# A change to a kernel

A Trainium2 kernel in raw Bass. Each change is traced through the code before it is run; then its result is given, and at the end why.

## The inputs

The reference program's inputs, by name, type and shape:

~~~text
x: float32 [4, 256, 128]
ctx_1024: float32 [4, 512, 128]
mask_Bx1xSxS2_ik1: int32 [4, 1, 256, 512]
L0_xattn_W_out: float32 [128, 128]
L0_xattn_b_out: float32 [128]
L0_ffn_gate_w: float32 [8, 128]
L0_ffn_gate_bias: float32 [8]
L0_ffn_w1: float32 [8, 256, 128]
L0_ffn_w2: float32 [8, 128, 256]
L0_ffn_w3: float32 [8, 256, 128]
L0_ffn_sw1: float32 [256, 128]
L0_ffn_sw2: float32 [128, 256]
L0_ffn_sw3: float32 [256, 128]
~~~

## The kernel

This version passes the check below. Parts that the changes do not touch are left out, as marked.

~~~python
from contextlib import ExitStack
import numpy as np
import concourse.bass as bass
from concourse import mybir
F32 = mybir.dt.float32
BF16 = mybir.dt.bfloat16
I32 = mybir.dt.int32
U32 = mybir.dt.uint32
F32R = mybir.dt.float32r
ALU = mybir.AluOpType
ACT = mybir.ActivationFunctionType
AX = mybir.AxisListType
P = 128
B, SQ, D, SK = 4, 256, 128, 512
HEADS, DH = 16, 8
GH = 4
GROUPS = HEADS // GH
STEPS = B * GROUPS
KT = SK // P
QT = SQ // P
TOK = B * SQ
TT = TOK // P
E, INTER, TOPK = 8, 256, 2
MT = INTER // P
HALF = 512
NHALF = TOK // HALF
HT = HALF // P
EPS = 1e-5
MASKED = -99957650920014020608.0
SCALE = 1.0 / float(np.sqrt(DH))
LOWEST = -3.0e38
MINUS_ONES = 0xBF80BF80
K_PARTS = [0, 0, 0, 1, 1, 2]
Q_PARTS = [0, 1, 2, 0, 1, 0]
SLOTS = len(K_PARTS)
SHIFT_ROW = 64
SUM_ROW = DH
C_ID, C_LT = 0, P
C_W = P + E * E
W_SLOTS = 5
UNITS = ([(e, 0) for e in range(W_SLOTS)] + [(e, 1) for e in range(1, W_SLOTS)]
         + [(e, h) for e in range(W_SLOTS, E + 1) for h in range(NHALF)] + [(0, 1)])
LAST = len(UNITS) - 1
CUT = LAST - 1
LAG = 2
def routed(v):
    return sum(e > 0 for e, _ in UNITS[:v])
def split_behind(v):
    e = W_SLOTS + (v - W_SLOTS - LAG) // 2
    return e if v >= W_SLOTS + LAG and (v - W_SLOTS - LAG) % 2 == 0 and e <= E else None
def gated(v, m=MT - 1):
    return v + 1 if v < CUT else CUT + MT * (v - CUT) + m + 1
def slot(e):
    return 1 + (e - 1) % (W_SLOTS - 1) if e else 0
def last_unit(e):
    return max(v for v, (f, _) in enumerate(UNITS) if f == e)
def half_units(h):
    return [v for v, (_, g) in enumerate(UNITS) if g == h]
def build(nc, xT, ctxT, ctx, mask, wo, bo, gateT, gbias, ffn, cst, outT, comb):
    with ExitStack() as st:
        def sb(name, shape, dt=F32):
            return st.enter_context(nc.sbuf_tensor(name, shape, dt))
        def sem(name):
            return st.enter_context(nc.semaphore(name))
        def sems(name, n=2):
            return [sem(f"{name}{i}") for i in range(n)]
        cs = sb("cs", [P, C_W])
        ident = cs[:, C_ID:C_ID + P]
        mean_w = sb("mean_w", [P, P])[:]
        ones = sb("ones", [P, P])[:]
        lower = cs[:, C_LT:C_LT + E * E]
# ... lines 72 to 75 left out
        mask_i = sb("mask_i", [P, 2 * QT, SK], I32)
        mask_b = sb("mask_b", [P, B * QT, SK], BF16)
        wo_sb = sb("wo_sb", [P, D])
        bo_sb = sb("bo_sb", [P, 1])
# ... lines 80 to 82 left out
        q_part = sb("q_part", [P, 3, SQ], BF16)
        k_rest = sb("k_rest", [P, SK])
        q_rest = sb("q_rest", [P, SQ])
        k_st = [sb(f"k_st{i}", [P, HEADS, SK], BF16) for i in range(2)]
        q_st = [sb(f"q_st{i}", [P, HEADS, SQ], BF16) for i in range(2)]
        v_st = sb("v_st", [P, GROUPS, KT, GH, 32])
        junk = sb("junk", [P, QT, SK], BF16)
# ... lines 90 to 98 left out
        dif = [sb(f"dif{i}", [P, SQ]) for i in range(2)]
# ... lines 100 to 104 left out
        qn = sb("qn", [P, SQ])
        x1 = sb("x1", [P, TOK])
# ... lines 107 to 117 left out
        cwT = sb("cwT", [E * HT, P])
        w_raw = [sb(f"w_raw{i}", [P, 3 * INTER]) for i in range(2)]
        w_p = [[sb(f"w_p{i}_{r}", [P, 3 * INTER], F32R)[:] for r in range(2)] for i in range(W_SLOTS - 2)]
        words = k_st[0][:].rearrange("p h k -> p (h k)").bitcast(F32R)
        w_p += [[words[:, 3 * INTER * (2 * i + r):3 * INTER * (2 * i + r + 1)] for r in range(2)] for i in range(2)]
        g_p = [[sb(f"g_p{i}_{r}", [P, MT, HALF], F32R) for r in range(2)] for i in range(2)]
        def reuse(i):
            return prob[0][:, i].rearrange("p j q -> p (j q)")
        sil = [reuse(0), reuse(1)]
        gat = [reuse(2), reuse(3)]
        cb = [prob[1][:, i, 0:HALF // SQ].rearrange("p j q -> p (j q)") for i in range(3)]
        ps = st.enter_context(nc.psum_tensor("ps", [P, 8, 512], F32))
        MAXB, PVB, MISC = 4, 6, 7
        H3 = [2, 4]
        def H1(v):
            return 0 if v else MAXB
        YB = 6
        cst_in, x0_in, x_in, k0_in, k_in, v_in, m0_in, m_in, wo_in, gate_in = [
            sem(n) for n in "cst_in x0_in x_in k0_in k_in v_in m0_in m_in wo_in gate_in".split()]
        k_stacked, q_stacked, shift_in = sems("k_stacked"), sems("q_stacked"), sems("shift_in")
        stack_zero, ones_ok = sems("stack_zero"), sems("ones_ok")
        consts_ok = sem("consts_ok")
        identb_ok, v_placed, v_zero, mask_ok = sem("identb_ok"), sem("v_placed"), sem("v_zero"), sem("mask_ok")
        kp_chain, kp_ok, qp_chain, qp_ok = sem("kp_chain"), sem("kp_ok"), sem("qp_chain"), sem("qp_ok")
        max_scored, max_taken = sem("max_scored"), sem("max_taken")
        sp_chain, sp_ok, srow_ok = sem("sp_chain"), sem("sp_ok"), sem("srow_ok")
        scored, exp_ok = sem("scored"), sem("exp_ok")
        pv_ok, pv_copied, pvt_ok, rsum_ok, on_ok = sem("pv_ok"), sem("pv_copied"), sem("pvt_ok"), sem("rsum_ok"), sem("on_ok")
        misc_written, oT_ok, x1_ok = sem("misc_written"), sem("oT_ok"), sem("x1_ok")
        dif_ok, sq_ok, var_ok = sems("dif_ok"), sems("sq_ok"), sems("var_ok")
        rstd_ok, diag_ok, norm_ok = sems("rstd_ok"), sems("diag_ok"), sems("norm_ok")
        xh_ok, xl_ok = sem("xh_ok"), sem("xl_ok")
        lg_ok, r_chain, ex_in, ex_ok, cw_ok, cwT_ok = (
# ... lines 151 to 156 left out
        gat_ok, gh_ok, gl0_ok, gl_ok, y_ok, ot_ok, out_done = (
            sem("gat_ok"), sem("gh_ok"), sem("gl0_ok"), sem("gl_ok"), sem("y_ok"), sem("ot_ok"), sem("out_done"))
        def low_ready(v, m=MT - 1):
            return (gl_ok, gated(v, m) - 1) if v else (gl0_ok, 1)
        def misc_ops(n, u, place):
# ... lines 162 to 180 left out
        VALUES_AT = {0: (0, 1), 1: (2, 3)}
        TURN_AT = 3
        SPLIT_AT = [(4, 1), (5, 0), (9, 0), (13, 0), (14, 1)]
# ... lines 184 to 188 left out
        misc_at = {op: i for i, op in enumerate(misc_all)}
        block = st.enter_context(nc.Block())
        @block.sync
        def _(sp):
            sp.dma_start(xt[:, 0:SQ], xT[:, 0:SQ]).then_inc(x0_in, 16)
            sp.dma_start(cs[:], cst).then_inc(cst_in, 16)
            sp.dma_start(mask_i[:, 0:QT, :], mask[0:SQ].rearrange("(t p) k -> p t k", p=P)).then_inc(m0_in, 16)
            def stack(b):
                i = b % 2
                if b >= 2:
                    sp.wait_ge(scored, KT * GROUPS * (b - 1))
                else:
                    sp.wait_ge(stack_zero[i], 2)
                for parts, st, part_of, stacked, chain, done in (
                        (K_PARTS, k_st[i], k_part, k_stacked[i], kp_chain, kp_ok),
                        (Q_PARTS, q_st[i], q_part, q_stacked[i], qp_chain, qp_ok)):
                    for part, ready in enumerate([(chain, 3 * b + 1), (chain, 3 * b + 3), (done, b + 1)]):
                        sp.wait_ge(*ready)
                        for s in range(SLOTS):
                            if parts[s] == part:
                                sp.dma_start(st[DH * s:DH * s + DH, :, :], part_of[:, part, :]).then_inc(stacked, 16)
            stack(0)
            sp.dma_start(xt[:, SQ:], xT[:, SQ:]).then_inc(x_in, 16)
            sp.dma_start(mask_i[:, QT:, :], mask[SQ:2 * SQ].rearrange("(t p) k -> p t k", p=P)).then_inc(m_in, 16)
            for e in range(2):
                sp.dma_start(w_raw[e][:], ffn[e]).then_inc(w_in[e], 16)
            for b in range(1, B):
                stack(b)
                if b + 1 < B:
                    sp.wait_ge(mask_ok, b)
                    i = (b + 1) % 2
                    sp.dma_start(mask_i[:, QT * i:QT * (i + 1), :],
                                 mask[SQ * (b + 1):SQ * (b + 2)].rearrange("(t p) k -> p t k", p=P)
                                 ).then_inc((m0_in, m_in)[i], 16)
            def load_w(e):
                sp.wait_ge(wl_ok, e - 1)
                sp.dma_start(w_raw[e % 2][:], ffn[e]).then_inc(w_in[e % 2], 16)
            def load_cb(v):
                e, h = UNITS[v]
                k = routed(v)
                if k >= 3:
                    sp.wait_ge(scaled_ok, k - 2)
                sp.dma_start(cb[k % 3], comb[e - 1:e, HALF * h:HALF * (h + 1)].broadcast_to([P, HALF])
                             ).then_inc(cb_in[k % 3], 16)
            def store_comb(h):
                sp.wait_ge(cwT_ok, h + 1)
                sp.dma_start(comb[:, HALF * h:HALF * (h + 1)].rearrange("e (t p) -> e t p", p=P), cwT[:]
                             ).then_inc(comb_out, 16)
                sp.wait_ge(comb_out, 16 * (h + 1))
            for e in range(2, W_SLOTS):
                load_w(e)
            store_comb(0)
            load_w(W_SLOTS)
            sp.wait_ge(pv_ok, STEPS)
            for v in range(1, W_SLOTS):
                load_cb(v)
            store_comb(1)
            for v in range(W_SLOTS, LAST):
                load_cb(v)
                if split_behind(v) and split_behind(v) < E:
                    load_w(split_behind(v) + 1)
            for h in range(NHALF):
                sp.wait_ge(ot_ok, h + 1)
                sp.dma_start(outT[:, h * HALF:(h + 1) * HALF], x1[:, h * HALF:(h + 1) * HALF]).then_inc(out_done, 16)
            sp.wait_ge(out_done, 16 * NHALF)
        @block.scalar
        def _(act):
            act.dma_start(kT[:, 0, :], ctxT[0]).then_inc(k0_in, 16)
            def square(i, b):
                act.wait_ge(dif_ok[i], b + 1)
                nc.scalar.activation(sq[i][:], dif[i][:], ACT.Square).then_inc(sq_ok[i], 1)
            square(0, 0)
            for first in (x0_in, cst_in, k0_in, m0_in):
                act.wait_ge(first, 16)
            act.dma_start(vN[:], ctx.rearrange("(t p) d -> p t d", p=P)).then_inc(v_in, 16)
            act.dma_start(kT[:, 1:, :], ctxT[1:].rearrange("b d k -> d b k")).then_inc(k_in, 16)
            act.dma_start(wo_sb[:], wo).then_inc(wo_in, 16)
# ... lines 266 to 268 left out
            def shift_row(n):
                b, g = divmod(n, GROUPS)
                act.wait_ge(misc_written, misc_at["shift", n] + 1)
                if n >= 2:
                    act.wait_ge(shift_in[n % 2], 16 * (n // 2))
                nc.scalar.copy(s_row[:, n % 2, :], ps[0:3 * GH, MISC, 0:SQ // 2].bitcast(BF16)).then_inc(srow_ok, 1)
                act.wait_ge(srow_ok, n + 1)
                if g == 0 and b >= 2:
                    act.wait_ge(scored, KT * GROUPS * (b - 1))
                if n == 0:
# ... lines 279 to 283 left out
            def pv_copy(n):
                act.wait_ge(pv_ok, n + 1)
                if n:
                    act.wait_ge(pvt_ok, n)
                nc.scalar.copy(pv_sb[:], ps[:, PVB, 0:SQ]).then_inc(pv_copied, 1)
            def oT_copy(b):
                act.wait_ge(misc_written, misc_at["oT", b] + 1)
                nc.scalar.copy(oT[:], ps[:, MISC, 0:SQ]).then_inc(oT_ok, 1)
            def cwT_copy(h):
                act.wait_ge(misc_written, misc_at["cwT", h] + 1)
                if h:
                    act.wait_ge(comb_out, 16 * h)
                nc.scalar.copy(cwT[:], ps[0:E * HT, MISC, 0:P]).then_inc(cwT_ok, 1)
            def route_exp(h):
                act.wait_ge(ex_in, h + 1)
                nc.scalar.activation(ex[:], ex[:], ACT.Exp).then_inc(ex_ok, 1)
            def x_high(b):
                act.wait_ge(norm_ok[1], b + 1)
                c = slice(SQ * b, SQ * (b + 1))
                nc.scalar.copy(xn2_p[0][:, c], xn2[:, c]).then_inc(xh_ok, 1)
            def w_high(e):
                act.wait_ge(w_in[e % 2], 16 * (e // 2 + 1))
                if e == 3:
                    act.wait_ge(scored, KT * GROUPS * (B - 1))
                if e >= W_SLOTS:
                    act.wait_ge(y_ok, last_unit(e - W_SLOTS + 1) + 1)
                nc.scalar.copy(w_p[slot(e)][0], w_raw[e % 2][:]).then_inc(wh_ok, 1)
            def misc_use(what, i):
                if what == "shift":
                    shift_row(i)
                if what == "mean1":
                    square(0, i)
                if what == "mean2":
                    square(1, i)
                if what == "oT":
                    oT_copy(i)
                if what == "cwT":
                    cwT_copy(i)
# ... lines 322 to 342 left out
            def silu(v):
                act.wait_ge(h1_ok, v + 1)
                if v >= 2:
                    act.wait_ge(gat_ok, v - 1)
                nc.scalar.activation(sil[v % 2], ps[:, H1(v):H1(v) + MT, :].rearrange("p m t -> p (m t)"),
                                     ACT.Silu).then_inc(sil_ok, 1)
            def gate_high(v):
                act.wait_ge(gat_ok, v + 1)
                if v >= 2:
                    act.wait_ge(y_ok, v - 1)
                nc.scalar.copy(g_p[v % 2][0][:].rearrange("p m t -> p (m t)"), gat[v % 2]).then_inc(gh_ok, 1)
            pv_copy(STEPS - 1)
            silu(0)
# ... lines 356 to 367 left out
            cwT_copy(1)
            for v in range(5, LAST):
                silu(v)
                gate_high(v - 1)
                if split_behind(v):
                    w_high(split_behind(v))
            def gate_high_tile(v, m):
                act.wait_ge(gat_ok, gated(v, m))
                if m == 0:
                    act.wait_ge(y_ok, v - 1)
                nc.scalar.copy(g_p[v % 2][0][:, m, :], gat[v % 2][:, HALF * m:HALF * (m + 1)]).then_inc(gh_ok, 1)
            for m in range(MT):
                gate_high_tile(CUT, m)
            for m in range(MT):
                act.wait_ge(h1_ok, LAST + m + 1)
                nc.scalar.activation(sil[LAST % 2][:, HALF * m:HALF * (m + 1)], ps[:, m, :], ACT.Silu).then_inc(sil_ok, 1)
            for m in range(MT):
                gate_high_tile(LAST, m)
        @block.gpsimd
        def _(pool):
            G = nc.gpsimd
            G.memset(mhalf[:], -0.5).then_inc(v_zero, 1)
            G.memset(k_st[0][:].bitcast(U32), 0).then_inc(stack_zero[0], 1)
            pool.wait_ge(stack_zero[0], 2)
            G.memset(k_st[0][SHIFT_ROW:SHIFT_ROW + 3, :, :].bitcast(U32), MINUS_ONES).then_inc(ones_ok[0], 1)
            pool.wait_ge(ones_ok[0], 1)
            pool.wait_ge(v_zero, 1)
            def power(i, b):
                pool.wait_ge(var_ok[i], b + 1)
                G.tensor_tensor(rstd[i][:], vareps[i][:], mhalf[:], ALU.pow).then_inc(rstd_ok[i], 1)
            def split_q(b):
                pool.wait_ge(norm_ok[0], b + 1)
                pool.wait_ge(q_stacked[(b - 1) % 2], 16 * SLOTS * ((b - 1) // 2 + 1))
                G.tensor_copy(q_part[:, 0, :], qn[:]).then_inc(qp_chain, 1)
                pool.wait_ge(qp_chain, 3 * b + 1)
                G.tensor_tensor(q_rest[:], qn[:], q_part[:, 0, :], ALU.subtract).then_inc(qp_chain, 1)
                pool.wait_ge(qp_chain, 3 * b + 2)
                G.tensor_copy(q_part[:, 1, :], q_rest[:]).then_inc(qp_chain, 1)
                pool.wait_ge(qp_chain, 3 * b + 3)
                G.tensor_tensor(q_part[:, 2, :], q_rest[:], q_part[:, 1, :], ALU.subtract).then_inc(qp_ok, 1)
            def split_k(b):
                pool.wait_ge(k_stacked[(b - 1) % 2], 16 * SLOTS * ((b - 1) // 2 + 1))
                G.tensor_copy(k_part[:, 0, :], kT[:, b, :]).then_inc(kp_chain, 1)
                pool.wait_ge(kp_chain, 3 * b + 1)
                G.tensor_tensor(k_rest[:], kT[:, b, :], k_part[:, 0, :], ALU.subtract).then_inc(kp_chain, 1)
                pool.wait_ge(kp_chain, 3 * b + 2)
                G.tensor_copy(k_part[:, 1, :], k_rest[:]).then_inc(kp_chain, 1)
                pool.wait_ge(kp_chain, 3 * b + 3)
                G.tensor_tensor(k_part[:, 2, :], k_rest[:], k_part[:, 1, :], ALU.subtract).then_inc(kp_ok, 1)
            def shift_parts(n):
                i = n % 2
                pool.wait_ge(max_taken, QT * GH * (n + 1))
                if n >= 2:
                    pool.wait_ge(srow_ok, n - 1)
# ... lines 422 to 429 left out
            def place_v(n):
                b, g = divmod(n, GROUPS)
                if n >= GROUPS:
                    pool.wait_ge(pv_ok, n - GROUPS + 1)
                G.tensor_copy(
                    v_st[:, g, :, :, 0:DH],
                    vN[:, KT * b:KT * b + KT, GH * DH * g:GH * DH * (g + 1)].rearrange("p t (j d) -> p t j d", d=DH)
                ).then_inc(v_placed, 1)
            def split_x(b):
                pool.wait_ge(norm_ok[1], b + 1)
                c = slice(SQ * b, SQ * (b + 1))
                G.tensor_copy(xn2_p[0][:, c], xn2[:, c]).then_inc(xh_ok, 1)
                pool.wait_ge(xh_ok, b + 1)
                G.tensor_tensor(xn2_p[1][:, c], xn2[:, c], xn2_p[0][:, c].bitcast(F32), ALU.subtract).then_inc(xl_ok, 1)
            def w_low(e):
                pool.wait_ge(wh_ok, e + 1)
                i = slot(e)
                G.tensor_tensor(w_p[i][1], w_raw[e % 2][:], w_p[i][0].bitcast(F32), ALU.subtract).then_inc(wl_ok, 1)
            power(0, 0)
            G.memset(v_st[:], 0.0).then_inc(v_zero, 1)
            pool.wait_ge(v_zero, 2)
            G.memset(v_st[:, :, :, :, SUM_ROW:SUM_ROW + 1], 1.0).then_inc(v_zero, 1)
            G.memset(k_st[1][:].bitcast(U32), 0).then_inc(stack_zero[1], 1)
            pool.wait_ge(stack_zero[1], 2)
            G.memset(k_st[1][SHIFT_ROW:SHIFT_ROW + 3, :, :].bitcast(U32), MINUS_ONES).then_inc(ones_ok[1], 1)
            pool.wait_ge(ones_ok[1], 1)
            pool.wait_ge(v_zero, 3)
            shift_parts(0)
            power(0, 1)
            shift_parts(1)
            pool.wait_ge(v_in, 16)
            place_v(0)
# ... lines 462 to 464 left out
            for n in range(STEPS):
                b, g = divmod(n, GROUPS)
                for u in range(KT):
                    for what, i in misc_ops(n, u, "a"):
# ... lines 469 to 485 left out
            def scale(v):
                k = routed(v)
                pool.wait_ge(cb_in[k % 3], 16 * (k // 3 + 1))
                pool.wait_ge(sil_ok, v + 1)
                s = sil[v % 2].rearrange("p (m t) -> p m t", m=MT)
                G.tensor_tensor(s, s, cb[k % 3].unsqueeze(1).broadcast_to([P, MT, HALF]), ALU.mult
                                ).then_inc(scaled_ok, 1)
# ... lines 493 to 495 left out
            G.tensor_tensor(g_p[0][1][:].rearrange("p m t -> p (m t)"), gat[0],
                            g_p[0][0][:].bitcast(F32).rearrange("p m t -> p (m t)"), ALU.subtract).then_inc(gl0_ok, 1)
            scale(2)
            scale(3)
# ... lines 500 to 505 left out
        def _(dve):
            V = nc.vector
            def norm_dif(i, b):
                src = (xt, x1)[i]
                dve.wait_ge(misc_written, misc_at[f"mean{i + 1}", b] + 1)
                if i == 1:
                    dve.wait_ge(x1_ok, b + 1)
                V.tensor_tensor(dif[i][:], src[:, SQ * b:SQ * (b + 1)], ps[:, MISC, 0:SQ],
                                ALU.subtract).then_inc(dif_ok[i], 1)
            def norm_var(i, b):
                dve.wait_ge(misc_written, misc_at[f"var{i + 1}", b] + 1)
                V.tensor_scalar(vareps[i][:], ps[:, MISC, 0:QT], EPS, None, ALU.add).then_inc(var_ok[i], 1)
            def norm_diag(i, b):
                dve.wait_ge(rstd_ok[i], b + 1)
                for t in range(QT):
                    ins = V.tensor_scalar(diag[i][:, t, :], ident, rstd[i][:, t:t + 1], None, ALU.mult)
                ins.then_inc(diag_ok[i], 1)
            def norm_out(i, b):
                dve.wait_ge(misc_written, misc_at[f"bc{i + 1}", b] + 1)
                if i == 0 and b:
                    dve.wait_ge(qp_ok, b)
                out = (qn[:], xn2[:, SQ * b:SQ * (b + 1)])[i]
                V.tensor_tensor(out, dif[i][:], ps[:, MISC, 0:SQ], ALU.mult).then_inc(norm_ok[i], 1)
            def masks(b):
                dve.wait_ge((m0_in, m_in)[b % 2], 16 * (b // 2 + 1))
                i = b % 2
                V.tensor_scalar(mask_b[:, QT * b:QT * (b + 1), :], mask_i[:, QT * i:QT * (i + 1), :], 0.0, MASKED,
                                ALU.is_equal, ALU.mult).then_inc(mask_ok, 1)
            def row_max(n, j, tiles=range(QT)):
                b = n // GROUPS
                if n >= 2 and j == 0 and tiles[0] == 0:
                    dve.wait_ge(sp_ok, n - 1)
                for t in tiles:
                    dve.wait_ge(max_scored, QT * (GH * n + j) + t + 1)
                    V.tensor_tensor_reduce(out=junk[:, t, :], in0=ps[:, MAXB + t, :], in1=mask_b[:, QT * b + t, :],
                                           scale=1.0, scalar=LOWEST, op0=ALU.add, op1=ALU.max,
                                           accum_out=rmax[:, n % 2, t, j:j + 1]).then_inc(max_taken, 1)
            def normalize(n):
                b, g = divmod(n, GROUPS)
                dve.wait_ge(pvt_ok, n + 1)
                o = ps[:, PVB, SQ:2 * SQ].rearrange("p (t j d) -> p t j d", t=QT, j=GH)
                V.reciprocal(rsum[:], o[:, :, :, SUM_ROW]).then_inc(rsum_ok, 1)
                dve.wait_ge(rsum_ok, n + 1)
                if g == 0 and b:
                    dve.wait_ge(misc_written, misc_at["oT", b - 1] + 1)
                V.tensor_tensor(o_nat[:, :, GH * g:GH * (g + 1), :], o[:, :, :, 0:DH],
                                rsum[:].unsqueeze(3).broadcast_to([P, QT, GH, DH]), ALU.mult).then_inc(on_ok, 1)
            def residual(b):
                dve.wait_ge(misc_written, misc_at["wout", b] + 1)
                if b == 0:
                    dve.wait_ge(wo_in, 32)
                V.scalar_tensor_tensor(out=x1[:, SQ * b:SQ * (b + 1)], in0=ps[:, MISC, 0:SQ], scalar=bo_sb[:, 0:1],
                                       in1=xt[:, SQ * b:SQ * (b + 1)], op0=ALU.add, op1=ALU.add).then_inc(x1_ok, 1)
            def gate_copy(b):
                dve.wait_ge(misc_written, misc_at["gate", b] + 1)
                V.tensor_copy(lg[:, QT * b:QT * (b + 1), :],
                              ps[:, MISC, 0:QT * E].rearrange("p (t e) -> p t e", e=E)).then_inc(lg_ok, 1)
            def misc_use(what, i):
                if what in ("mean1", "mean2"):
                    norm_dif(int(what[-1]) - 1, i)
                if what in ("var1", "var2"):
                    norm_var(int(what[-1]) - 1, i)
                if what in ("bc1", "bc2"):
                    norm_out(int(what[-1]) - 1, i)
                if what == "wout":
                    residual(i)
                if what == "gate":
                    gate_copy(i)
            def split(part, rest, src, chain, done, before=0):
                V.tensor_copy(part[:, 0, :], src).then_inc(chain, 1)
                dve.wait_ge(chain, before + 1)
                V.tensor_tensor(rest[:], src, part[:, 0, :], ALU.subtract).then_inc(chain, 1)
                dve.wait_ge(chain, before + 2)
                V.tensor_copy(part[:, 1, :], rest[:]).then_inc(chain, 1)
                dve.wait_ge(chain, before + 3)
                V.tensor_tensor(part[:, 2, :], rest[:], part[:, 1, :], ALU.subtract).then_inc(done, 1)
            steps = [0]
            def link(ins):
                steps[0] += 1
                ins.then_inc(r_chain, 1)
                dve.wait_ge(r_chain, steps[0])
            def route_scores(h):
                dve.wait_ge(lg_ok, 2 * (h + 1))
                l = lg[:, HT * h:HT * (h + 1), :]
                link(V.tensor_reduce(r1[:], l, AX.X, ALU.max))
                V.tensor_tensor(ex[:], l, r1[:].unsqueeze(2).broadcast_to([P, HT, E]), ALU.subtract).then_inc(ex_in, 1)
            def route_weights(h):
                dve.wait_ge(ex_ok, h + 1)
                if h == 0:
                    dve.wait_ge(gate_in, 32)
                link(V.tensor_reduce(r1[:], ex[:], AX.X, ALU.add))
                link(V.reciprocal(r1[:], r1[:]))
                link(V.tensor_tensor(scr[:], ex[:], r1[:].unsqueeze(2).broadcast_to([P, HT, E]), ALU.mult))
                link(V.tensor_tensor(bia[:], scr[:], gb_sb[:].unsqueeze(1).broadcast_to([P, HT, E]), ALU.add))
                other = bia[:].unsqueeze(2).broadcast_to([P, HT, E, E])
# ... lines 601 to 606 left out
                link(V.tensor_tensor(gtm[:], gtm[:], eqm[:], ALU.add))
                link(V.tensor_reduce(rank[:], gtm[:], AX.X, ALU.add))
                if h:
                    dve.wait_ge(misc_written, misc_at["cwT", h - 1] + 1)
                V.scalar_tensor_tensor(out=cw[:].rearrange("p e t -> p t e"), in0=rank[:], scalar=float(TOPK),
                                       in1=scr[:], op0=ALU.is_lt, op1=ALU.mult).then_inc(cw_ok, 1)
            V.memset(mean_w, 1.0 / D).then_inc(consts_ok, 1)
            V.memset(ones, 1.0).then_inc(consts_ok, 1)
            V.memset(q_st[0][:].bitcast(U32), 0).then_inc(stack_zero[0], 1)
            dve.wait_ge(x0_in, 16)
            norm_dif(0, 0)
            dve.wait_ge(k0_in, 16)
            V.tensor_copy(k_part[:, 0, :], kT[:, 0, :]).then_inc(kp_chain, 1)
            dve.wait_ge(kp_chain, 1)
            V.tensor_tensor(k_rest[:], kT[:, 0, :], k_part[:, 0, :], ALU.subtract).then_inc(kp_chain, 1)
            norm_var(0, 0)
            dve.wait_ge(kp_chain, 2)
            V.tensor_copy(k_part[:, 1, :], k_rest[:]).then_inc(kp_chain, 1)
            dve.wait_ge(kp_chain, 3)
            V.tensor_tensor(k_part[:, 2, :], k_rest[:], k_part[:, 1, :], ALU.subtract).then_inc(kp_ok, 1)
            dve.wait_ge(cst_in, 16)
            norm_diag(0, 0)
            V.tensor_copy(identb[:, 0, :], ident).then_inc(identb_ok, 1)
            V.tensor_copy(identb[:, 1, :], ident).then_inc(identb_ok, 1)
            norm_out(0, 0)
            dve.wait_ge(norm_ok[0], 1)
            split(q_part, q_rest, qn[:], qp_chain, qp_ok)
            masks(0)
            V.memset(q_st[1][:].bitcast(U32), 0).then_inc(stack_zero[1], 1)
            dve.wait_ge(k_in, 16)
            dve.wait_ge(k_stacked[0], 16 * SLOTS)
            split(k_part, k_rest, kT[:, 1, :], kp_chain, kp_ok, 3)
            dve.wait_ge(mask_ok, 1)
            for j in range(GH):
                row_max(0, j)
            misc_use("mean1", 1)
            row_max(1, 0)
            row_max(1, 1)
            row_max(1, 2)
# ... lines 646 to 648 left out
            for n in range(STEPS):
                b, g = divmod(n, GROUPS)
                for u in range(KT):
                    if n + 2 < STEPS:
                        if u == 0 and (n + 2) % GROUPS == 0:
                            dve.wait_ge(mask_ok, (n + 2) // GROUPS + 1)
                        row_max(n + 2, u, [0])
# ... lines 656 to 674 left out
            def gate_unit(v):
                dve.wait_ge(h3_ok, v + 1)
                if UNITS[v][0]:
                    dve.wait_ge(scaled_ok, routed(v + 1))
                else:
                    dve.wait_ge(sil_ok, v + 1)
                if v >= 2:
                    dve.wait_ge(*low_ready(v - 2))
                bank = H3[v % 2]
                V.tensor_tensor(gat[v % 2], sil[v % 2], ps[:, bank:bank + MT, :].rearrange("p m t -> p (m t)"),
                                ALU.mult).then_inc(gat_ok, 1)
            def gate_low(v):
                dve.wait_ge(gh_ok, v + 1)
                V.tensor_tensor(g_p[v % 2][1][:].rearrange("p m t -> p (m t)"), gat[v % 2],
                                g_p[v % 2][0][:].bitcast(F32).rearrange("p m t -> p (m t)"),
                                ALU.subtract).then_inc(gl_ok, 1)
# ... lines 691 to 708 left out
            for v in range(4, CUT):
                gate_unit(v)
                gate_low(v)
            for v in range(CUT, LAST + 1):
                tiles = [slice(HALF * m, HALF * (m + 1)) for m in range(MT)]
                dve.wait_ge(h3_ok, v + 1)
                dve.wait_ge(*low_ready(v - 2))
                for m in range(MT):
                    if v == LAST:
                        dve.wait_ge(sil_ok, LAST + m + 1)
                    else:
                        dve.wait_ge(scaled_ok, routed(v + 1))
                    V.tensor_tensor(gat[v % 2][:, tiles[m]], sil[v % 2][:, tiles[m]], ps[:, H3[v % 2] + m, :],
                                    ALU.mult).then_inc(gat_ok, 1)
                for m in range(MT):
                    dve.wait_ge(gh_ok, gated(v, m))
                    V.tensor_tensor(g_p[v % 2][1][:, m, :], gat[v % 2][:, tiles[m]],
                                    g_p[v % 2][0][:, m, :].bitcast(F32), ALU.subtract).then_inc(gl_ok, 1)
            for h in range(NHALF):
                dve.wait_ge(y_ok, half_units(h)[-1] + 1)
                V.tensor_tensor(x1[:, h * HALF:(h + 1) * HALF], ps[:, YB + h, :], x1[:, h * HALF:(h + 1) * HALF],
                                ALU.add).then_inc(ot_ok, 1)
        @block.tensor
        def _(pe):
            T = nc.tensor
            READ = {"mean1": dif_ok[0], "mean2": dif_ok[1], "var1": var_ok[0], "var2": var_ok[1], "bc1": norm_ok[0],
                    "bc2": norm_ok[1], "shift": srow_ok, "wout": x1_ok, "gate": lg_ok, "oT": oT_ok, "cwT": cwT_ok}
            def misc_free(k):
                if k:
                    what, i = misc_all[k - 1]
                    pe.wait_ge(READ[what], i + 1)
            def misc_op(what, i):
                misc_free(misc_at[what, i])
                out = ps[:, MISC, :]
                if what in ("mean1", "mean2"):
                    src = xt if what == "mean1" else x1
                    if what == "mean1":
                        pe.wait_ge(*((x_in, 16) if i else (x0_in, 16)))
                    else:
                        pe.wait_ge(x1_ok, i + 1)
                    ins = T.matmul(out[:, 0:SQ], mean_w, src[:, SQ * i:SQ * (i + 1)], start=True, stop=True)
                if what in ("var1", "var2"):
                    z = int(what[-1]) - 1
# ... lines 752 to 767 left out
                if what == "wout":
                    if i == 0:
                        pe.wait_ge(wo_in, 32)
                    pe.wait_ge(oT_ok, i + 1)
                    ins = T.matmul(out[:, 0:SQ], wo_sb[:], oT[:], start=True, stop=True)
                if what == "gate":
                    if i == 0:
                        pe.wait_ge(gate_in, 32)
                    pe.wait_ge(norm_ok[1], i + 1)
                    for t in range(QT):
                        ins = T.matmul(out[:, E * t:E * (t + 1)], xn2[:, SQ * i + P * t:SQ * i + P * (t + 1)], gate_sb[:],
                                       start=True, stop=True)
                if what == "cwT":
                    pe.wait_ge(cw_ok, i + 1)
                    ins = T.transpose(out[0:E * HT, 0:P], cw[:].rearrange("p e t -> p (e t)"), ident)
                ins.then_inc(misc_written, 1)
            def max_scores(n, j, tiles=range(QT)):
                b, g = divmod(n, GROUPS)
                if g == 0 and j == 0 and tiles[0] == 0:
                    pe.wait_ge(ones_ok[b % 2], 1)
                    pe.wait_ge(k_stacked[b % 2], 16 * SLOTS * (b // 2 + 1))
                    pe.wait_ge(q_stacked[b % 2], 16 * SLOTS * (b // 2 + 1))
                h = GH * g + j
                for t in tiles:
                    r = QT * (GH * n + j) + t
                    if r >= QT:
                        pe.wait_ge(max_taken, r - QT + 1)
                    T.matmul(ps[:, MAXB + t, :], q_st[b % 2][:, h, P * t:P * (t + 1)], k_st[b % 2][:, h, :],
                             start=True, stop=True).then_inc(max_scored, 1)
            def scores(n, u):
                b, g = divmod(n, GROUPS)
                if u == 0:
                    pe.wait_ge(shift_in[n % 2], 16 * (n // 2 + 1))
                if KT * n + u >= 2:
                    pe.wait_ge(exp_ok, KT * n + u - 1)
                for a in range(2):
                    out = ps[:, 2 * (u % 2) + a, :]
                    for c in range(2):
                        h = GH * g + 2 * a + c
                        T.matmul(out[:, SQ * c:SQ * (c + 1)], k_st[b % 2][:, h, P * u:P * (u + 1)], q_st[b % 2][:, h, :],
                                 start=(c == 0), stop=False, skip_group_check=True)
                    for t in range(QT):
                        ins = T.matmul(out.rearrange("p (c q) -> p c q", c=2)[:, :, P * t:P * (t + 1)],
                                       mask_b[:, QT * b + t, P * u:P * (u + 1)], identb[:],
                                       start=False, stop=(t == QT - 1), skip_group_check=True)
                ins.then_inc(scored, 1)
            def values(n, tiles):
                pe.wait_ge(exp_ok, KT * n + tiles[-1] + 1)
                if tiles[0] == 0:
                    pe.wait_ge(v_placed, n + 1)
                    if n:
                        pe.wait_ge(on_ok, n)
                for u in tiles:
                    for j in range(GH):
                        ins = T.matmul(ps[32 * j:32 * j + 32, PVB, 0:SQ], v_st[:, n % GROUPS, u, j, :],
                                       prob[n % 2][:, u, j, :], start=(u == 0), stop=(u == KT - 1),
                                       skip_group_check=True)
                if tiles[-1] == KT - 1:
                    ins.then_inc(pv_ok, 1)
            def transpose_out(n):
                pe.wait_ge(pv_copied, n + 1)
                for t in range(QT):
                    ins = T.transpose(ps[:, PVB, SQ + P * t:SQ + P * (t + 1)], pv_sb[:, P * t:P * (t + 1)], ident)
                ins.then_inc(pvt_ok, 1)
            def three(bank, lhs, rhs, start=True, stop=True):
                for k, (a, b) in enumerate([(0, 0), (0, 1), (1, 0)]):
                    ins = T.matmul(ps[:, bank, :], lhs[a], rhs[b], start=start and k == 0, stop=stop and k == 2,
                                   skip_group_check=True)
                return ins
            def w_part(v, first):
                w = w_p[slot(UNITS[v][0])]
                return [w[r][:, first:first + P] for r in range(2)]
            def h1(v, tiles=range(MT)):
                e, h = UNITS[v]
                pe.wait_ge(wl_ok, e + 1)
                pe.wait_ge(xl_ok, 2 * (h + 1))
                if v == 1:
                    pe.wait_ge(exp_ok, KT * STEPS - 1)
                if v > 1:
                    pe.wait_ge(sil_ok, v)
                x = [xn2_p[r][:, HALF * h:HALF * (h + 1)] for r in range(2)]
                for m in tiles:
                    ins = three(H1(v) + m, w_part(v, P * m), x)
                    if m == MT - 1 or v == LAST:
                        ins.then_inc(h1_ok, 1)
            pe.wait_ge(consts_ok, 2)
            misc_op("mean1", 0)
            misc_op("var1", 0)
            misc_op("bc1", 0)
            pe.wait_ge(identb_ok, 2)
            pe.wait_ge(cst_in, 16)
# ... lines 859 to 868 left out
            for n in range(STEPS):
                for u in range(KT):
                    if (n, u) == (STEPS - 1, 0):
                        pe.wait_ge(max_taken, QT * GH * STEPS)
                        h1(0)
                    if n + 2 < STEPS:
# ... lines 875 to 880 left out
                    if u == TURN_AT and n:
                        transpose_out(n - 1)
                    if u in VALUES_AT and n:
                        values(n - 1, VALUES_AT[u])
                    for op in misc_ops(n, u, "b"):
                        misc_op(*op)
            def h3(v, tiles=range(MT)):
                h = UNITS[v][1]
                if v >= 2:
                    pe.wait_ge(gat_ok, v - 1)
                elif v == 1:
                    pe.wait_ge(sil_ok, 1)
                else:
                    pe.wait_ge(exp_ok, KT * STEPS)
                x = [xn2_p[r][:, HALF * h:HALF * (h + 1)] for r in range(2)]
                for m in tiles:
                    ins = three(H3[v % 2] + m, w_part(v, INTER + P * m), x)
                if tiles[-1] == MT - 1:
                    ins.then_inc(h3_ok, 1)
            def down(v):
                h = UNITS[v][1]
                for m in range(MT):
                    pe.wait_ge(*low_ready(v, m))
                    ins = three(YB + h, w_part(v, 2 * INTER + P * m), [g_p[v % 2][r][:, m, :] for r in range(2)],
                                start=(v == half_units(h)[0] and m == 0), stop=(v == half_units(h)[-1] and m == MT - 1))
                ins.then_inc(y_ok, 1)
            last = B - 1
            values(STEPS - 1, range(KT - 1))
            values(STEPS - 1, [KT - 1])
            h1(1, [0])
            transpose_out(STEPS - 1)
            h1(1, [1])
            misc_op("oT", last)
            h3(0, [0])
            misc_op("wout", last)
            h3(0, [1])
            misc_op("mean2", last)
            h3(1)
# ... lines 919 to 944 left out
def kernel(**inputs):
# ... lines 946 to 949 left out
    def up(w, sw):
        return np.concatenate([sw[None], w]).transpose(0, 2, 1)[:, order]
    def down(w, sw):
        w = np.concatenate([sw[None], w])[:, order].transpose(0, 2, 1)
        return w.reshape(E + 1, MT, P, D).transpose(0, 2, 1, 3).reshape(E + 1, P, MT * D)
# ... lines 955 to 967 left out
    args = [nc.dram_tensor(k, v.shape, mybir.dt.from_np(v.dtype), kind="ExternalInput").ap() for k, v in arrays.items()]
    out = nc.dram_tensor("out_0_dram", (P, TOK), F32, kind="ExternalOutput").ap()
    comb = nc.dram_tensor("comb_dram", (E, TOK), F32, kind="Internal").ap()
# ... lines 971 to 977 left out
~~~

## The check

Each version is built for the chip and then run in the instruction-level simulator with its race detector on. The run must end, and the outputs must be finite and agree with the reference within bounds. A version can fail by a data race, a semaphore race, a deadlock, NaN or inf, wrong values, a read of memory that it has not written, or a refusal by the build. The simulator fills memory that was never written with NaN and refuses most reads of bytes that still belong to an earlier tile.

## Change 1, to the kernel above

~~~diff
--- before.py
+++ after.py
@@ -56,6 +56,8 @@
     return max(v for v, (f, _) in enumerate(UNITS) if f == e)
 def half_units(h):
     return [v for v, (_, g) in enumerate(UNITS) if g == h]
+OUTPUTS = [(slice(0, HALF), half_units(0)[-1] + 1)] + [
+    (slice(HALF + SQ * i, HALF + SQ * (i + 1)), LAST + 1) for i in range(HALF // SQ)]
 def build(nc, xT, ctxT, ctx, mask, wo, bo, gateT, gbias, ffn, cst, outT, comb):
     with ExitStack() as st:
         def sb(name, shape, dt=F32):
@@ -129,6 +131,8 @@
         ps = st.enter_context(nc.psum_tensor("ps", [P, 8, 512], F32))
         MAXB, PVB, MISC = 4, 6, 7
         H3 = [2, 4]
+        def max_bank(n, j, t):
+            return (2 if n < 2 and j % 2 else MAXB) + t
         def H1(v):
             return 0 if v else MAXB
         YB = 6
@@ -247,10 +251,10 @@
                 load_cb(v)
                 if split_behind(v) and split_behind(v) < E:
                     load_w(split_behind(v) + 1)
-            for h in range(NHALF):
-                sp.wait_ge(ot_ok, h + 1)
-                sp.dma_start(outT[:, h * HALF:(h + 1) * HALF], x1[:, h * HALF:(h + 1) * HALF]).then_inc(out_done, 16)
-            sp.wait_ge(out_done, 16 * NHALF)
+            for i, (c, _) in enumerate(OUTPUTS):
+                sp.wait_ge(ot_ok, i + 1)
+                sp.dma_start(outT[:, c], x1[:, c]).then_inc(out_done, 16)
+            sp.wait_ge(out_done, 16 * len(OUTPUTS))
         @block.scalar
         def _(act):
             act.dma_start(kT[:, 0, :], ctxT[0]).then_inc(k0_in, 16)
@@ -389,8 +393,6 @@
             G.memset(mhalf[:], -0.5).then_inc(v_zero, 1)
             G.memset(k_st[0][:].bitcast(U32), 0).then_inc(stack_zero[0], 1)
             pool.wait_ge(stack_zero[0], 2)
-            G.memset(k_st[0][SHIFT_ROW:SHIFT_ROW + 3, :, :].bitcast(U32), MINUS_ONES).then_inc(ones_ok[0], 1)
-            pool.wait_ge(ones_ok[0], 1)
             pool.wait_ge(v_zero, 1)
             def power(i, b):
                 pool.wait_ge(var_ok[i], b + 1)
@@ -446,6 +448,9 @@
                 i = slot(e)
                 G.tensor_tensor(w_p[i][1], w_raw[e % 2][:], w_p[i][0].bitcast(F32), ALU.subtract).then_inc(wl_ok, 1)
             power(0, 0)
+            pool.wait_ge(rstd_ok[0], 1)
+            G.memset(k_st[0][SHIFT_ROW:SHIFT_ROW + 3, :, :].bitcast(U32), MINUS_ONES).then_inc(ones_ok[0], 1)
+            pool.wait_ge(ones_ok[0], 1)
             G.memset(v_st[:], 0.0).then_inc(v_zero, 1)
             pool.wait_ge(v_zero, 2)
             G.memset(v_st[:, :, :, :, SUM_ROW:SUM_ROW + 1], 1.0).then_inc(v_zero, 1)
@@ -537,7 +542,9 @@
                     dve.wait_ge(sp_ok, n - 1)
                 for t in tiles:
                     dve.wait_ge(max_scored, QT * (GH * n + j) + t + 1)
-                    V.tensor_tensor_reduce(out=junk[:, t, :], in0=ps[:, MAXB + t, :], in1=mask_b[:, QT * b + t, :],
+                    if n < 2 and n + j:
+                        dve.wait_ge(max_taken, QT * (GH * n + j - 1) + t + 1)
+                    V.tensor_tensor_reduce(out=junk[:, t, :], in0=ps[:, max_bank(n, j, t), :], in1=mask_b[:, QT * b + t, :],
                                            scale=1.0, scalar=LOWEST, op0=ALU.add, op1=ALU.max,
                                            accum_out=rmax[:, n % 2, t, j:j + 1]).then_inc(max_taken, 1)
             def normalize(n):
@@ -571,8 +578,9 @@
                     residual(i)
                 if what == "gate":
                     gate_copy(i)
-            def split(part, rest, src, chain, done, before=0):
-                V.tensor_copy(part[:, 0, :], src).then_inc(chain, 1)
+            def split(part, rest, src, chain, done, before=0, high=True):
+                if high:
+                    V.tensor_copy(part[:, 0, :], src).then_inc(chain, 1)
                 dve.wait_ge(chain, before + 1)
                 V.tensor_tensor(rest[:], src, part[:, 0, :], ALU.subtract).then_inc(chain, 1)
                 dve.wait_ge(chain, before + 2)
@@ -628,9 +636,11 @@
             norm_diag(0, 0)
             V.tensor_copy(identb[:, 0, :], ident).then_inc(identb_ok, 1)
             V.tensor_copy(identb[:, 1, :], ident).then_inc(identb_ok, 1)
+            dve.wait_ge(misc_written, misc_at["bc1", 0] + 1)
+            V.tensor_tensor(q_part[:, 0, :], dif[0][:], ps[:, MISC, 0:SQ], ALU.mult).then_inc(qp_chain, 1)
             norm_out(0, 0)
             dve.wait_ge(norm_ok[0], 1)
-            split(q_part, q_rest, qn[:], qp_chain, qp_ok)
+            split(q_part, q_rest, qn[:], qp_chain, qp_ok, high=False)
             masks(0)
             V.memset(q_st[1][:].bitcast(U32), 0).then_inc(stack_zero[1], 1)
             dve.wait_ge(k_in, 16)
@@ -724,10 +734,10 @@
                     dve.wait_ge(gh_ok, gated(v, m))
                     V.tensor_tensor(g_p[v % 2][1][:, m, :], gat[v % 2][:, tiles[m]],
                                     g_p[v % 2][0][:, m, :].bitcast(F32), ALU.subtract).then_inc(gl_ok, 1)
-            for h in range(NHALF):
-                dve.wait_ge(y_ok, half_units(h)[-1] + 1)
-                V.tensor_tensor(x1[:, h * HALF:(h + 1) * HALF], ps[:, YB + h, :], x1[:, h * HALF:(h + 1) * HALF],
-                                ALU.add).then_inc(ot_ok, 1)
+            for c, y_there in OUTPUTS:
+                dve.wait_ge(y_ok, y_there)
+                h, first = divmod(c.start, HALF)
+                V.tensor_tensor(x1[:, c], ps[:, YB + h, first:first + c.stop - c.start], x1[:, c], ALU.add).then_inc(ot_ok, 1)
         @block.tensor
         def _(pe):
             T = nc.tensor
@@ -790,14 +800,17 @@
                 h = GH * g + j
                 for t in tiles:
                     r = QT * (GH * n + j) + t
-                    if r >= QT:
-                        pe.wait_ge(max_taken, r - QT + 1)
-                    T.matmul(ps[:, MAXB + t, :], q_st[b % 2][:, h, P * t:P * (t + 1)], k_st[b % 2][:, h, :],
+                    ring = QT * (2 if n < 2 else 1)
+                    if r >= ring:
+                        pe.wait_ge(max_taken, r - ring + 1)
+                    T.matmul(ps[:, max_bank(n, j, t), :], q_st[b % 2][:, h, P * t:P * (t + 1)], k_st[b % 2][:, h, :],
                              start=True, stop=True).then_inc(max_scored, 1)
             def scores(n, u):
                 b, g = divmod(n, GROUPS)
                 if u == 0:
                     pe.wait_ge(shift_in[n % 2], 16 * (n // 2 + 1))
+                if (n, u) == (0, 1):
+                    pe.wait_ge(max_taken, QT * GH * 2)
                 if KT * n + u >= 2:
                     pe.wait_ge(exp_ok, KT * n + u - 1)
                 for a in range(2):
~~~

### Trace

1. The hunks, in order.
 - `OUTPUTS`: three column ranges of `x1`/`outT`, each with a `y_ok` count.
 - `max_bank(n, j, t)`: bank 2+t for odd j when n<2, else 4+t.
 - SP stores follow `OUTPUTS` (`ot_ok`, `out_done`).
 - Pool: the `MINUS_ONES` memset of `k_st[0]` and its `ones_ok[0]` wait move behind `power(0, 0)` and a new wait on `rstd_ok[0]`.
 - `row_max`: a new bank choice and a new wait on `max_taken`.
 - `split`: a `high` flag.
 - DVE prologue: `q_part[:, 0, :]` is computed straight from `dif[0]` and the MISC bank.
 - The final DVE adds follow `OUTPUTS`.
 - `max_scores`: a ring of 4 for n<2.
 - `scores`: (0,1) waits `max_taken` 16.

2. `OUTPUTS` by value: HALF=512 and SQ=256, so the entries are (0:512, last half-0 unit + 1), (512:768, LAST+1) and (768:1024, LAST+1). `divmod(c.start, HALF)` gives (0,0), (1,0), (1,256). The PSUM operands are bank 6 columns 0:512, bank 7 columns 0:256 and bank 7 columns 256:512, with widths 512, 256, 256 matching `x1[:, c]`. All 1024 columns are covered once. `UNITS` ends in (0,1), so `half_units(1)[-1]` is LAST and both second-half pieces wait for the last `down`.

3. Stores: `ot_ok` reaches 1, 2, 3 from one DVE queue, and SP waits 1, 2, 3 before each store. `out_done` ends at 3·16=48, and the only printed wait on it is 16·len(OUTPUTS)=48, the full total, so no partial DMA count can satisfy it. Each piece is read by DMA only after its own add, and the later adds touch other columns.

4. The bank ring, first trips. r = 2(4n+j)+t. r0, r1 use banks 4, 5; r2, r3 use 2, 3; r4, r5 use 4, 5; r6, r7 use 2, 3. Is a bank rewritten before DVE has read it? r4 waits `max_taken >= 1`, the read of r0 in bank 4. r6 waits 3, the read of r2 in bank 2. r8 (n=1, j=0, bank 4) waits 5, the read of r4. r15 waits 12, the read of r11 in bank 3. The printed DVE row maxima run in r order, so each count names the right read.

5. The change of ring: r16 (n=2, bank 4) waits 16−2+1=15. The last reader of bank 4 was r12, count 13. r17 in bank 5 waits 16, past r13's 14. From there the old ring of 2 applies, up to r127. Reader and writer call the same `max_bank`, so the banks agree.

6. Could the deeper ring let two DVE writes of `junk[:, t, :]` run unordered? Formerly the score of r could not be there before r−2 was taken. Now it can, and the added wait, `QT * (GH * n + j - 1) + t + 1`, equals r−1: r2 waits 1, r3 waits 2, r8 waits 7, r15 waits 14. That is exactly the completion of r−2, the previous writer of the same slot. For n=0, j=0 no writer precedes. For r16, PE's wait for 15 comes before its `max_scored`, which covers r14. DVE's new waits name its own earlier instructions, so they cannot block it.

7. Banks 2 and 3 are also score banks: `out = ps[:, 2 * (u % 2) + a, :]` uses them at u=1. The first such use is (0,1), and it now waits `max_taken >= QT * GH * 2` = 16, meaning every n=0 and n=1 maximum is read. Scores (0,0) use banks 0 and 1. Later steps have n+2≥2 maxima in banks 4 and 5 only. `h3` in banks 2 and 3 comes after `exp_ok` 64. Thus no bank conflict with `scores`, provided PE issues the n=1 maxima before (0,1).

8. Can that wait hang? The PE lines 859 to 868 and 875 to 880 and DVE lines 646 to 648 are left out, so the exact place of `max_scores(1, 3)` is unseen. The printed DVE code has `row_max(1, 0)` to `row_max(1, 2)` ahead of its loop, and its loop starts at n+2, so row 3 of n=1 belongs before that loop too. Its r15 needs `max_scored` 16. Nothing printed makes DVE need `scores(0, 1)` before that point. The other PE waits in this stretch only became weaker. A hang would need an unseen PE order, which the lines do not show.

9. Pool move: the zero memset of `k_st[0]` is followed by the retained `pool.wait_ge(stack_zero[0], 2)`, so the later −1 memset is ordered behind it. Rows 64 to 66 are disjoint from the stack DMAs' rows 0 to 47. Readers in PE wait `ones_ok[b % 2] >= 1`. The `v_zero` wait for `mhalf` stays in front of `power`.

10. Does the delayed memset close a cycle? `power(0, 0)` needs `var_ok[0]`, hence mean1 and var1 on PE, which stand before any printed `ones_ok` wait, and DVE's `norm_dif`, `norm_var`, none of which needs `ones_ok`. `rstd_ok[0]` 1 is raised by `power(0, 0)` itself. The chain ends at DMAs and memsets, so it is acyclic.

11. The new DVE multiply: fp32 SBUF `dif[0]`, fp32 PSUM MISC, bf16 SBUF output; one PSUM tensor input, which is legal. The page on VectorE in the Trainium skill gives fp32 internal compute, so rounding the product to bf16 should match rounding `qn`, within any printed tolerance. It waits for bc1 in `misc_written`, which lies behind var1 and so behind `dif_ok`.

12. The count of `qp_chain`: the direct write makes 1, the subtraction 2, the second copy 3, then `qp_ok` 1. `split(..., high=False)` waits 1, 2, 3 with before=0. SP's waits for b=0 are 1, 3, and `qp_ok` 1. Pool's b=1 split still starts its chain at 4. `split` for `k_part` keeps `high=True` with before=3.

13. Might PE overwrite MISC while the added multiply still reads it? PE's next misc write waits `norm_ok[0]`, raised by `norm_out`, the next instruction on the same DVE queue. The queue is strict FIFO, and the VectorE page says the next op does not start until the pipe has emptied, so the earlier PSUM read is finished when `norm_out` completes. No value crosses between those two instructions; `q_rest` reads both results only after waits on `norm_ok[0]` and `qp_chain`.

14. Weighing: every new bank use has its release count, the lost `junk` order is restored by its own wait, and counts stay whole. The riskiest new access is the use of banks 2 and 3 for early maxima, closed by `pe.wait_ge(max_taken, QT * GH * 2)` in `scores`. The remaining doubt is the unseen PE prologue order. The forecast is a pass.

Verdict before the run: it passes the check (chance of passing: 88 in 100).

### Result

The version passed the check.

## Why change 1 passed

A near version failed with a data race:

~~~text
PsumBankConflict: PSUM bank conflict (core 0): DVE READ(ps) and the earlier PE WRITE(ps) both use PSUM bank 7, partitions 0-31, and nothing orders them: the earlier instruction is PE instruction #1341 and engine DVE is only synchronized with PE instructions through #1338.
Prior Instruction I-3500 :  PE Matmult out=[dt.float32@ps_set+3840:[[4096, 128], [1, 256]]] in=[dt.float32r@g_p1_0_set+768:[[1024, 128], [1, 256]], dt.float32r@w_p0_1_set+640:[[768, 128], [1, 128]]] start_tensor_calc=False stop_tensor_calc=True tile_size=(128, 128) tile_position=(0, 0)  update:S[y_ok]++1
[cut]
~~~

From that version to this one:

~~~diff
--- before.py
+++ after.py
@@ -58,5 +58,5 @@
     return [v for v, (_, g) in enumerate(UNITS) if g == h]
 OUTPUTS = [(slice(0, HALF), half_units(0)[-1] + 1)] + [
-    (slice(HALF + SQ * i, HALF + SQ * (i + 1)), LAST + 1 + i) for i in range(HALF // SQ)]
+    (slice(HALF + SQ * i, HALF + SQ * (i + 1)), LAST + 1) for i in range(HALF // SQ)]
 def build(nc, xT, ctxT, ctx, mask, wo, bo, gateT, gbias, ffn, cst, outT, comb):
     with ExitStack() as st:
@@ -843,7 +843,7 @@
                     ins = T.transpose(ps[:, PVB, SQ + P * t:SQ + P * (t + 1)], pv_sb[:, P * t:P * (t + 1)], ident)
                 ins.then_inc(pvt_ok, 1)
-            def three(bank, lhs, rhs, start=True, stop=True, columns=slice(HALF)):
+            def three(bank, lhs, rhs, start=True, stop=True):
                 for k, (a, b) in enumerate([(0, 0), (0, 1), (1, 0)]):
-                    ins = T.matmul(ps[:, bank, columns], lhs[a], rhs[b], start=start and k == 0, stop=stop and k == 2,
+                    ins = T.matmul(ps[:, bank, :], lhs[a], rhs[b], start=start and k == 0, stop=stop and k == 2,
                                    skip_group_check=True)
                 return ins
@@ -915,11 +915,7 @@
                 for m in range(MT):
                     pe.wait_ge(*low_ready(v, m))
-                    end = v == half_units(h)[-1] and m == MT - 1
-                    pieces = [slice(SQ * i, SQ * (i + 1)) for i in range(HALF // SQ)] if v == LAST and end else [slice(HALF)]
-                    for c in pieces:
-                        ins = three(YB + h, w_part(v, 2 * INTER + P * m), [g_p[v % 2][r][:, m, c] for r in range(2)],
-                                    start=(v == half_units(h)[0] and m == 0), stop=end, columns=c)
-                        if m == MT - 1:
-                            ins.then_inc(y_ok, 1)
+                    ins = three(YB + h, w_part(v, 2 * INTER + P * m), [g_p[v % 2][r][:, m, :] for r in range(2)],
+                                start=(v == half_units(h)[0] and m == 0), stop=(v == half_units(h)[-1] and m == MT - 1))
+                ins.then_inc(y_ok, 1)
             last = B - 1
             values(STEPS - 1, range(KT - 1))
~~~

The likeliest place to break is the end of the second half, where the output add is cut in two but both pieces read one PSUM bank. `YB + h` is 6+1 = 7 for columns 0:256 and 256:512 alike.

The line that keeps it right is `(slice(HALF + SQ * i, HALF + SQ * (i + 1)), LAST + 1)`. `down` raises `y_ok` once per unit, after its last matmul, so LAST+1 is reached only when every write of bank 7 has finished.

The near version gave the pieces `LAST + 1 + i` and cut the last tile (m = MT - 1) of the last `down` by column, with an increment per piece. The first add could then start while PE wrote columns 256:512. The message shows this: offset 3840 is 7·512+256, the write carries `update:S[y_ok]++1`, and DVE is synchronized only through #1338. #1341 is three instructions later, the length of one `three` call. The DVE side is likely the add of columns 0:256, whose instruction is not printed.

The deciding rule is the PSUM page's: two engines on one bank and quadrant collide even at disjoint columns. The message applies it to bank 7, partitions 0-31.

Banks 2 and 3, the other new sharing, are released by `pe.wait_ge(max_taken, QT * GH * 2)`, 16.

The trace in hindsight. The forecast was right. Step 2 decided it, with "both second-half pieces wait for the last `down`", though it never posed the bank 7 collision as a question and step 14 named banks 2 and 3 as the riskiest access.

Step 13 is false where it says "the next op does not start until the pipe has emptied": the VectorE page adds that a next op that is not held starts earlier. Its conclusion can rest on the strict FIFO queue alone.

The numbers of steps 4 to 7 and 12 recount correctly. Step 8 rested on left-out PE and DVE lines; the pass settles that no hang occurs there in the simulator, and that the rounding in step 11 stays within the bounds. No run shows the chip.

To carry over. When a final PSUM read is cut into column pieces to start earlier, check that each piece's wait covers every matmul that writes the same bank and quadrant, since disjoint columns do not prevent a collision.
